# A change to a kernel

A Trainium2 kernel in raw Bass. Each change is traced through the code before it is run; then its result is given, and at the end why.

## The inputs

From the reference program:

~~~python
kernel_name = 'mk_early_fusion_d2_tok_img1024_r4_7502e7'
~~~

The reference program's inputs, by name, type and shape:

~~~text
x: float32 [32, 3, 224, 224]
txt: float32 [32, 77, 256]
L0_tok_W: float32 [768, 256]
L0_attn_Wq: float32 [1024, 256]
L0_attn_Wk: float32 [256, 256]
L0_attn_Wv: float32 [256, 256]
L0_attn_Wo: float32 [256, 1024]
L0_ffn_U1: float32 [256, 64]
L0_ffn_V1: float32 [64, 1024]
L0_ffn_b1: float32 [1024]
L0_ffn_U2: float32 [1024, 64]
L0_ffn_V2: float32 [64, 256]
L0_ffn_b2: float32 [256]
L1_attn_Wq: float32 [16, 256, 16]
L1_attn_Wk: float32 [16, 256, 16]
L1_attn_Wv: float32 [16, 256, 16]
L1_attn_gn_weight: float32 [256]
L1_attn_gn_bias: float32 [256]
L1_attn_Wout: float32 [256, 256]
L1_ffn_gate_w: float32 [256, 8]
L1_ffn_gate_b: float32 [8]
L1_ffn_expert_w: float32 [8, 256, 512]
L1_ffn_expert_b: float32 [8, 512]
L1_ffn_out_w: float32 [512, 256]
L1_ffn_out_b: float32 [256]
~~~

## The kernel

This version passes the check below. Parts that the changes do not touch are left out, as marked.

~~~python
import concourse.bass as bass
import numpy as np
from concourse import mybir
from contextlib import ExitStack
F32 = mybir.dt.float32
F32R = mybir.dt.float32r
U32 = mybir.dt.uint32
ALU = mybir.AluOpType
ACT = mybir.ActivationFunctionType
B, IMG_TOK, TXT_TOK, D = 32, 196, 77, 256
S = IMG_TOK + TXT_TOK
SP = S + 1
P = 128
CH = [(0, 128), (128, 128), (256, S - 256)]
PATCH_F = 768
FK = PATCH_F // P
NH, NKV, HD = 16, 4, 64
CAP = 30.0
D_FF, RANK = 1024, 64
MF = D_FF // P
RP = 8
NE, EH = 8, 512
# ... lines 23 to 26 left out
TW = S + 1 - 256
def build(nc, xT, txt, consts, w, out):
    ctx = ExitStack()
    with ctx:
        def sb(name, shape, dt=F32):
            return ctx.enter_context(nc.sbuf_tensor(name, shape, dt))
        def sem(name):
            return ctx.enter_context(nc.semaphore(name))
# ... lines 35 to 41 left out
        wq = halves("wq", [P, 2, NH * HD])
        wk = halves("wk", [P, 2, 2 * NKV * HD])
        wv = halves("wv", [P, 2, NKV * HD])
        wo = halves("wo", [P, 8, D])
        u1 = halves("u1", [P, 2, P])
        v1 = halves("v1", [P, D_FF])
        rwq = halves("rwq", [P, 2, D])
        rwk = halves("rwk", [P, 2, D])
# ... lines 50 to 57 left out
        wout = sb("wout", [P, 2, D])
# ... lines 59 to 65 left out
        tmask = sb("tmask", [CH[2][1], TW])
# ... lines 67 to 73 left out
        banks = ctx.enter_context(nc.psum_tensor("banks", [P, 8, 512], F32))
        psum = [banks[:, n, :] for n in range(8)]
        S_BANK, O_BANK, D_BANK, Y = psum[0:2], psum[2], psum[3], psum[4:8]
        QKV_BANK = [psum[0], psum[1], Y[0], Y[3]]
        def three(x, w):
            return ((x[0], w[0]), (x[0], w[1]), (x[1], w[0]))
        stage1 = ExitStack()
        with stage1:
            def sb1(name, shape, dt=F32):
                return stage1.enter_context(nc.sbuf_tensor(name, shape, dt))
# ... lines 84 to 119 left out
            def _(sp):
# ... lines 121 to 133 left out
            def _(pool):
# ... lines 135 to 148 left out
            def _(pe):
                pe.wait_ge(w_lo, 1)
                def embed(i, k, reuse):
# ... lines 152 to 156 left out
                    for t, (x, y, f) in enumerate(pairs):
                        mm = nc.tensor.matmul(psum[k][:, 0:D], x[:, k % 2, f, :], y[:, f, :], start=(t == 0), stop=(t == len(pairs) - 1))
# ... lines 159 to 166 left out
                for n in range(2 * NE):
# ... lines 168 to 171 left out
                    for t in range(4):
                        mm = nc.tensor.matmul(psum[n % 4][:, 0:D], ewT[:, e % 2, t, kd * P:(kd + 1) * P], ow[:, t, :],
                                              start=(t == 0), stop=(t == 3))
                    mm.then_inc(fuse_ps, 1)
                for t in range(4):
                    mm = nc.tensor.matmul(psum[4][0:NE, 0:D], ebT[:, t, :], ow[:, t, :], start=(t == 0), stop=(t == 3))
                mm.then_inc(fuse_ps, 1)
            @block.vector
            def _(dve):
# ... lines 181 to 215 left out
            def _(act):
# ... lines 217 to 256 left out
        with stage2:
            def sb2(name, shape, dt=F32):
                return stage2.enter_context(nc.sbuf_tensor(name, shape, dt))
            def sem2(name):
                return stage2.enter_context(nc.semaphore(name))
            h_in = sb2("h_in", [P, 3, D])
            h = sb2("h", [P, 3, D])
            h_out = sb2("h_out", [P, 3, D])
            st = {n: sb2(f"ln_st{n}", [P, 3, 6]) for n in (1, 2, 3)}
            mv = {n: sb2(f"ln_mv{n}", [P, 3, 2]) for n in (1, 2, 3)}
            ve = {n: sb2(f"ln_ve{n}", [P, 3]) for n in (1, 2, 3)}
            rs = {n: sb2(f"ln_rs{n}", [P, 3]) for n in (1, 2, 3)}
            xn = {n: sb2(f"xn{n}", [P, 3, D]) if n == 2 else h_in for n in (1, 2)}
            xt = {n: (sb2(f"xt_hi{n}", [P, 2, SP], F32R), sb2(f"xt_lo{n}", [P, 2, SP], F32R)) for n in (1, 2)}
            xn[3], xt[3] = xn[2], xt[2]
            qt = (sb2("qt_hi", [P, 8, SP], F32R), sb2("qt_lo", [P, 8, SP], F32R))
            kt = (sb2("kt_hi", [P, NKV, SP], F32R), sb2("kt_lo", [P, NKV, SP], F32R))
# ... lines 274 to 280 stand in the diff
            pt = sb2("pt", [P, SP], F32R)
            gelu = sb2("gelu", [P, MF, SP])
            qf = sb2("qf", [P, SP])
            rq = sb2("rq", [P, 2, 2, SP])
            rk = sb2("rk", [P, 2, SP])
            rkt = sb2("rkt", [P, 2, D])
            rv = sb2("rv", [P, 3, RP, 2, 32])
            state = sb2("state", [P, 4, P])
            rs_sb = [sb2("rs_sb", [P, 4, 2, 2, P]),
                     gelu[:, :, :].rearrange("p m t -> p (m t)")[:, 0:16 * P].rearrange("p (r m e q) -> p r m e q", r=4, m=2, e=2)]
            ct = sb2("ct", [P, 2, SP])
            gst = sb2("gst", [P, 2, 6])
            gmv = sb2("gmv", [P, 2, 2])
            gsq = sb2("gsq", [P, 2])
            gm = sb2("gm", [P, 2, 2])
# ... lines 296 to 300 left out
            gms = sb2("gms", [P, 2])
            gbi = sb2("gbi", [P, 2])
            zeroed = sem2("zeroed")
            hin_in = sem2("hin_in")
            h_in_dma = sem2("h_in_dma")
            hout_dma = sem2("hout_dma")
            ln_mv = {n: sem2(f"ln_mv_done{n}") for n in (1, 2, 3)}
            ln_rs = {n: sem2(f"ln_rs_done{n}") for n in (1, 2, 3)}
            xn_done = {n: sem2(f"xn_done{n}") for n in (1, 2, 3)}
            xt_ps = {n: sem2(f"xt_ps{n}") for n in (1, 2, 3)}
            xt_act = {n: sem2(f"xt_act{n}") for n in (1, 2, 3)}
            xt_dve = {n: sem2(f"xt_dve{n}") for n in (1, 2, 3)}
            oproj_ps, att_added = sem2("oproj_ps"), sem2("att_added")
            qkv_ps, qk_hi, qk_lo, v_saved = (sem2(n) for n in ("qkv_ps", "qk_hi", "qk_lo", "v_saved"))
# ... lines 315 to 320 stand in the diff
            qf_ps, qf_saved = sem2("qf_ps"), sem2("qf_saved")
            b2_added, ffo_ps, ffn_added = sem2("b2_added"), sem2("ffo_ps"), sem2("ffn_added")
            rq_ps, rq_saved = sem2("rq_ps"), sem2("rq_saved")
            rk_ps, rk_saved = sem2("rk_ps"), sem2("rk_saved")
            rv_ps, rv_saved = sem2("rv_ps"), sem2("rv_saved")
            rkt_ps, rkt_saved = sem2("rkt_ps"), sem2("rkt_saved")
            state_ps, state_saved = sem2("state_ps"), sem2("state_saved")
            rs_ps, rs_masked = sem2("rs_ps"), sem2("rs_masked")
            rpv_ps, ct_saved = sem2("rpv_ps"), sem2("ct_saved")
            gn_ps, gn_dve, gn_pool, cn_done = sem2("gn_ps"), sem2("gn_dve"), sem2("gn_pool"), sem2("cn_done")
            wo_ps, ret_added = sem2("wo_ps"), sem2("ret_added")
            XT_BANK = {1: 6, 2: 4, 3: 5}
# ... lines 333 to 342 stand in the diff
            def turns(eng, turn):
                turn(0, False, True)
                turn(1, True, True)
# ... lines 346 to 350 left out
            def _(sp):
                def load(dst, n, s):
# ... lines 353 to 355 left out
                    sp.dma_start(dst[:, 0, :], h_img[bass.ds(r, P), :]).then_inc(s, 16)
                    sp.dma_start(dst[0:k, 1, :], h_img[bass.ds(r + P, k), :]).then_inc(s, 16)
                    sp.dma_start(dst[k:P, 1, :], txt[bass.ds(t, P - k), :]).then_inc(s, 16)
                    sp.dma_start(dst[0:CH[2][1], 2, :], txt[bass.ds(t + P - k, CH[2][1]), :]).then_inc(s, 16)
                def turn(i, prev, nxt):
# ... lines 361 to 368 left out
                    else:
                        sp.wait_ge(ret_added, 3 * (i - 1) + 3)
                        store(i - 1)
                def store(n):
                    sp.dma_start(h_ret[bass.ds(n * S, 2 * P), :].rearrange("(c p) d -> p c d", p=P), h_out[:, 0:2, :])\
                        .then_inc(hout_dma, 16)
                    sp.dma_start(h_ret[bass.ds(n * S + 2 * P, CH[2][1]), :], h_out[0:CH[2][1], 2, :]).then_inc(hout_dma, 16)
# ... lines 376 to 379 left out
            def _(pool):
                def ln_pow(n, e):
                    pool.wait_ge(ln_mv[n], 3 * e + 3)
                    nc.gpsimd.tensor_tensor(ve[n][:, :], mv[n][:, :, 1], eps[:, :], ALU.add).then_inc(ln_rs[n], 1)
                    pool.wait_ge(ln_rs[n], 2 * e + 1)
                    nc.gpsimd.tensor_tensor(rs[n][:, :], ve[n][:, :], half[:, :], ALU.pow).then_inc(ln_rs[n], 1)
# ... lines 386 to 402 stand in the diff
                            pool.wait_ge(xn_done[2], 3 * a + 3)
                            nc.gpsimd.tensor_tensor(h[:, 0:2, :], h[:, 0:2, :], b2[:, None, :].to_broadcast([P, 2, D]), ALU.add)\
                                .then_inc(b2_added, 1)
                            nc.gpsimd.tensor_tensor(h[0:CH[2][1], 2, :], h[0:CH[2][1], 2, :], b2[0:CH[2][1], :], ALU.add)\
                                .then_inc(b2_added, 1)
                        if hh == 3 and nxt:
# ... lines 409 to 421 stand in the diff
                        .then_inc(ot_lo, 1)
                pool.wait_ge(zeroed, ZEROED)
                ln_pow(1, 0)
                turns(pool, turn)
            @block.scalar
            def _(act):
                def ln_evac(n, e):
                    act.wait_ge(xt_ps[n], e + 1)
                    nc.scalar.activation(xt[n][0][:, :, 0:S], banks[:, XT_BANK[n]:XT_BANK[n] + 2, 0:S], ACT.Copy).then_inc(xt_act[n], 1)
# ... lines 431 to 449 stand in the diff
                            if hh >= 4:
                                act.wait_ge(pv_ps, NH * i + hh - 3)
                            nc.scalar.activation(probs[:, hh % 4, :], S_BANK[hh % 2][:, 0:420], ACT.Tanh,
# ... lines 453 to 479 stand in the diff
                        for m in range(4 * hh - 8, 4 * hh - 4):
# ... lines 481 to 489 stand in the diff
                                cp = nc.scalar.activation(
# ... lines 491 to 498 stand in the diff
                                             ACT.Copy).then_inc(ct_saved, 1)
                    if hh == 14:
                        act.wait_ge(gn_dve, 12 * a + 12)
                        for m in range(2):
                            nc.scalar.activation(ct[:, m, 0:S], ct[:, m, 0:S], ACT.Identity,
                                                 scale=gsc[:, m:m + 1], bias=gbi[:, m:m + 1]).then_inc(cn_done, 1)
                act.wait_ge(zeroed, ZEROED)
                ln_evac(1, 0)
                turns(act, turn)
            @block.vector
            def _(dve):
                for t in [x[:, :, S:SP].bitcast(F32) for n in (1, 2) for x in xt[n]] + [
                          rv[:, :, :, :, :], mv[1][:, :, :], mv[2][:, :, :], mv[3][:, :, :], ct[:, :, :]]:
                    nc.vector.memset(t, 0.0).then_inc(zeroed, 1)
                nc.vector.memset(v[:, :, :, :], 1.0).then_inc(zeroed, 1)
                def ln_stats(n, e, src):
                    for c, (_, r) in enumerate(CH):
                        nc.vector.bn_stats(st[n][0:r, c, :], src[0:r, c, :])
                    dve.drain()
                    for c, (_, r) in enumerate(CH):
                        nc.vector.bn_aggr(mv[n][0:r, c, :], st[n][0:r, c, :]).then_inc(ln_mv[n], 1)
                def ln_apply(n, e, src):
                    dve.wait_ge(ln_rs[n], 2 * e + 2)
                    for c, (_, r) in enumerate(CH):
                        nc.vector.tensor_scalar(xn[n][0:r, c, :], src[0:r, c, :], mv[n][0:r, c, 0:1], rs[n][0:r, c:c + 1],
                                                ALU.subtract, ALU.mult).then_inc(xn_done[n], 1)
                def ln_evac(n, e):
                    dve.wait_ge(xt_act[n], e + 1)
                    nc.vector.tensor_tensor(xt[n][1][:, :, 0:S], banks[:, XT_BANK[n]:XT_BANK[n] + 2, 0:S],
                                            xt[n][0][:, :, 0:S].bitcast(F32), ALU.subtract).then_inc(xt_dve[n], 1)
# ... lines 529 to 588 stand in the diff
                                nc.vector.tensor_tensor(rq[:, m, e, :], RQ_BANK[m][:, 0:SP], dec_q[:, m, e, :], ALU.mult)\
                                    .then_inc(rq_saved, 1)
# ... lines 591 to 601 stand in the diff
                    for u in RS_AT.get(hh, ()):
                        dve.wait_ge(rs_ps, 9 * a + u + 1)
                        c = u // 4
                        n = CH[c][1]
                        if u == 8:
                            dve.wait_ge(rpv_ps, 3 * a + 1)
                            nc.vector.tensor_tensor(
                                rs_sb[0][0:n].rearrange("p r m e q -> p (r m e) q")[:, :, 0:n], RS_BANK(u)[0:n, 0:16 * n].rearrange("p (h q) -> p h q", q=n),
                                tri[0:n, None, 0:n].to_broadcast([n, NH, n]), ALU.mult).then_inc(rs_masked, 1)
                        else:
# ... lines 612 to 618 stand in the diff
                            nc.vector.bn_stats(gst[:, m, :], ct[:, m, 0:S]).then_inc(gn_dve, 1)
                        dve.drain()
                        for m in range(2):
                            nc.vector.bn_aggr(gmv[:, m, :], gst[:, m, :]).then_inc(gn_dve, 1)
                        dve.wait_ge(gn_dve, g + 4)
# ... lines 624 to 629 stand in the diff
                        nc.vector.tensor_tensor(gmm[:, :], gm[:, :, 0], gm[:, :, 0], ALU.mult).then_inc(gn_dve, 1)
                        dve.wait_ge(gn_dve, g + 8)
                        nc.vector.tensor_tensor(gvar[:, :], gm[:, :, 1], gmm[:, :], ALU.subtract).then_inc(gn_dve, 1)
                        dve.wait_ge(gn_pool, 2 * a + 2)
                        nc.vector.tensor_tensor(gsc[:, :], grs[:, :], gnw[:, :], ALU.mult).then_inc(gn_dve, 1)
                        dve.wait_ge(gn_dve, g + 10)
                        nc.vector.tensor_tensor(gms[:, :], gm[:, :, 0], gsc[:, :], ALU.mult).then_inc(gn_dve, 1)
                        dve.wait_ge(gn_dve, g + 11)
                        nc.vector.tensor_tensor(gbi[:, :], gnb[:, :], gms[:, :], ALU.subtract).then_inc(gn_dve, 1)
                    if hh == 15:
                        if not isinstance(a, int) or a > 0:
                            dve.wait_ge(hout_dma, 32 * a)
                        for c, (_, r) in enumerate(CH):
                            dve.wait_ge(wo_ps, 3 * a + c + 1)
                            nc.vector.tensor_tensor(h_out[0:r, c, :], Y[1 + c][0:r, 0:D], h[0:r, c, :], ALU.add).then_inc(ret_added, 1)
# ... lines 645 to 651 left out
            def _(pe):
                mm = nc.tensor.matmul
                def ln_transpose(n, e):
                    pe.wait_ge(xn_done[n], 3 * e + 3)
                    for k in range(2):
                        for c, (t, r) in enumerate(CH):
                            last = nc.tensor.transpose(psum[XT_BANK[n] + k][:, t:t + r], xn[n][0:r, c, k * P:(k + 1) * P], ident[0:r, 0:r])
                    last.then_inc(xt_ps[n], 1)
                def xt_ready(n, e):
                    pe.wait_ge(xt_dve[n], e + 1)
                def project(dst, pairs):
                    for t, (x, y) in enumerate(pairs):
                        last = mm(dst, x, y, start=(t == 0), stop=(t == len(pairs) - 1))
                    return last
                def features(dst, weight, cols, x):
                    return project(dst, [(w[:, k, cols[0]:cols[1]], y[:, k, :]) for k in range(2) for w, y in three(weight, x)])
                def tokens(dst, x, t, r, weight):
                    return project(dst, [(y[:, k, t:t + r], w[:, k, :]) for k in range(2) for y, w in three(x, weight)])
                def scores(i, hh):
                    g, j, s = hh // 4, hh // 2, 64 * (hh % 2)
# ... lines 672 to 677 stand in the diff
                    g, odd = hh // 4, hh % 2
# ... lines 679 to 685 stand in the diff
                        right = (probs[:, hh % 4, 0:SP], probs[:, hh % 4, SP:420], tail_p[:, hh % 2, hh // 2, :])[c]
                        last = mm(psum[2 + odd][:, t:SP], left, right, start=(c == 0), stop=(c == 2))
                    last.then_inc(pv_ps, 1)
                def turn(i, prev, nxt):
# ... lines 690 to 718 stand in the diff
                            s = 64 * (hh % 2)
                            last = project(psum[2 + hh % 2][0:r, hh // 2 * TW:(hh // 2 + 1) * TW],
# ... lines 721 to 763 stand in the diff
                            else:
                                pe.wait_ge(rk_saved, 2 * a + 1)
                            tokens(RV_BANK[c][0:r, 0:D], xt[3], t, r, rwv).then_inc(rv_ps, 1)
                        for c in range(2):
                            if c == 0:
                                pe.wait_ge(rk_saved, 2 * a + 2)
                            else:
# ... lines 771 to 777 stand in the diff
                            for m in range(2):
                                n = 2 * c + m
                                last = mm(Y[0][:, n * P:(n + 1) * P], rkt[:, c, m * P:(m + 1) * P], heads_of(c, m), start=True, stop=True)
                        last.then_inc(state_ps, 1)
                    for u in RS_AT.get(hh, ()):
# ... lines 783 to 787 left out
                        t, r = CH[c]
                        pairs = [pr + 4 * m for pr in range(4) for m in range(2)] if u == 8 else (u % 4, u % 4 + 4)
                        for n, pr in enumerate(pairs):
                            m, q = pr // 4, 32 * (pr % 4)
                            if n in (2, 4, 6):
                                pe.drain()
# ... lines 794 to 821 stand in the diff
                        pe.wait_ge(state_saved, a + 1)
                    else:
                        pe.wait_ge(ct_saved, 3 * a + c)
                    pe.wait_ge(rs_masked, 9 * a + (4, 8, 9)[c])
                    for m in range(2):
                        o = m * D
                        for cc in range(c):
                            for e in range(2):
                                mm(Y[0][:, o:o + r], state[:, 2 * cc + m, :], rq[:, m, e, t:t + r],
                                   start=(cc == 0 and e == 0), stop=False, skip_group_check=True)
                        for q in range(4):
                            pr = 4 * m + q
                            for e in range(2):
                                last = mm(Y[0][32 * q:32 * q + 32, o:o + r], rv[0:r, c, pr, e, :], rs_sb[c % 2][0:r, q, m, e, 0:r],
                                          start=(c == 0 and e == 0), stop=(e == 1), skip_group_check=True)
                    last.then_inc(rpv_ps, 1)
# ... lines 838 to 841 left out
        with stage3:
            def sb3(name, shape, dt=F32):
                return stage3.enter_context(nc.sbuf_tensor(name, shape, dt))
            def sem3(name):
                return stage3.enter_context(nc.semaphore(name))
# ... lines 847 to 871 left out
            XB, LB, HB, BB, EBK = psum[0], psum[1], psum[2], psum[3], psum[4:8]
# ... lines 873 to 875 left out
            def _(sp):
# ... lines 877 to 889 left out
            def _(pool):
# ... lines 891 to 900 left out
            def _(act):
# ... lines 902 to 923 left out
            def _(dve):
# ... lines 925 to 929 left out
                def normalise(n, k, r):
                    dve.wait_ge(e_rs, 2 * n + 2)
                    nc.vector.tensor_scalar(exn[0:r, k, :], eh[0:r, k, :], emv[0:r, k, 0:1], ers[0:r, k:k + 1],
                                            ALU.subtract, ALU.mult).then_inc(e_xn, 1)
# ... lines 934 to 988 left out
            def _(pe):
                mm = nc.tensor.matmul
                def turn_x(n, k, r):
                    pe.wait_ge(e_xn, n + 1)
                    for kk in range(2):
                        last = nc.tensor.transpose(XB[:, kk * P:kk * P + r], exn[0:r, k, kk * P:(kk + 1) * P], ident[0:r, 0:r])
                    last.then_inc(ext_ps, 1)
                def logits(n, k, r):
# ... lines 997 to 999 left out
                    for t, (x, g, kk) in enumerate(terms):
                        last = mm(LB[0:r, 0:NE], x[:, k, kk, 0:r], g[:, kk, :], start=(t == 0), stop=(t == 7))
# ... lines 1002 to 1007 left out
                def experts(n, k, r, q):
# ... lines 1009 to 1011 left out
                    for t, (x, g, kk) in enumerate(terms):
                        last = mm(EBK[q][0:r, :], x[:, k, kk, 0:r], g[:, kk, 2 * q:2 * q + 2, :], start=(t == 0), stop=(t == 5))
# ... lines 1014 to 1049 left out
        "wq": tiles(g["L0_attn_Wq"].T), "wk": tiles(np.concatenate([wkT, wkT], 2).reshape(D, 2 * NKV * HD)),
        "wv": tiles(g["L0_attn_Wv"].T), "wo": tiles(g["L0_attn_Wo"].T),
# ... lines 1052 to 1054 left out
        "rwq": tiles(heads(g["L1_attn_Wq"])), "rwk": tiles(heads(g["L1_attn_Wk"])), "rwv": tiles(heads(g["L1_attn_Wv"])),
        "gnw": g["L1_attn_gn_weight"].reshape(2, P).T, "gnb": g["L1_attn_gn_bias"].reshape(2, P).T,
        "wout": tiles(g["L1_attn_Wout"]), "gate_w": tiles(g["L1_ffn_gate_w"]),
# ... lines 1058 to 1094 left out
~~~

## The check

Each version is built for the chip and then run in the instruction-level simulator with its race detector on. The run must end, and the outputs must be finite and agree with the reference within bounds. A version can fail by a data race, a semaphore race, a deadlock, NaN or inf, wrong values, a read of memory that it has not written, or a refusal by the build. The simulator fills memory that was never written with NaN and refuses most reads of bytes that still belong to an earlier tile. The race detector takes semaphore waits and drains, with what follows from them, as order. Queue order serves between TensorE's matmuls and transposes, except in the row-tile case below; on another engine it does not order a compute instruction's write after an earlier compute instruction's read, whatever the distance. It also counts as data races, when nothing orders them, two engines on one PSUM bank and 32-partition quadrant, reads included; two matmuls from different row tiles of one tiling mode into one bank and quadrant; and two Pool instructions in which different Q7 cores both read or both write the same 16 partitions, the cores being counted from each operand's start partition. A wait on an engine's compute instruction covers its earlier compute instructions. Most reads of SBUF or PSUM bytes last written under another tensor's name are refused, padding included.

## Change 1, to the kernel above

~~~diff
--- before.py
+++ after.py
@@ -274,7 +274,7 @@
             v = sb2("v", [P, 3, 2 * NKV + 1, HD])
             probs = sb2("probs", [P, 4, 420])
             tail_p = sb2("tail_p", [CH[2][1], 2, NH // 2, TW])
-            den = sb2("den", [P, SP])
+            den = sb2("den", [P, 2, SP])
             ot_f = sb2("ot_f", [P, 2, SP])
             ot = (sb2("ot_hi", [P, 8, SP], F32R), sb2("ot_lo", [P, 8, SP], F32R))
             pt_hi = sb2("pt_hi", [P, SP], F32R)
@@ -315,6 +315,7 @@
             tail_ps, tail_act, tail_done = sem2("tail_ps"), sem2("tail_act"), sem2("tail_done")
             score_ps, cap_done, exp_done, prob_done = (sem2(n) for n in ("score_ps", "cap_done", "exp_done", "prob_done"))
             pv_ps, den_saved, inv_done = sem2("pv_ps"), sem2("den_saved"), sem2("inv_done")
+            pv_saved = sem2("pv_saved")
             ot_done, ot_hi, ot_lo = sem2("ot_done"), sem2("ot_hi_done"), sem2("ot_lo_done")
             p_ps, p_hi, p_saved = sem2("p_ps"), sem2("p_hi"), sem2("p_saved")
             ff_ps, gelu_done = sem2("ff_ps"), sem2("gelu_done")
@@ -333,10 +334,10 @@
             RV_BANK = (Y[3], Y[0], Y[1])
             def qkv_bank(u):
                 return QKV_BANK[u % 4]
-            OP_BANK = (Y[1], Y[2], Y[0])
+            OP_BANK = (Y[1][:, 0:D], Y[2][:, 0:D], psum[2][:, 0:D])
             ZEROED = 10
             RQ_BANK, RK_BANK, RKT_BANK = (Y[3], Y[0]), (Y[1], Y[2]), (Y[2], Y[3])
-            RS_AT = {9: (0, 1), 10: (2, 3), 11: (4, 5), 12: (6, 7, 8)}
+            RS_AT = {8: (0, 1), 9: (2, 3), 10: (4, 5), 11: (6, 7, 8)}
             def RS_BANK(u):
                 return Y[1 + u % 3]
             block = stage2.enter_context(nc.Block())
@@ -386,17 +387,19 @@
                 def turn(i, prev, nxt):
                     a = i - 1
                     if prev:
+                        attention_lo(a, 7)
                         ln_pow(2, a)
-                    if nxt is not None:
-                        pool.wait_ge(tail_act, 2 * i + 2)
-                        nc.gpsimd.tensor_tensor(tail_p[:, :, :, :].rearrange("p e h q -> p (e h) q"),
-                                                tail_p[:, :, :, :].rearrange("p e h q -> p (e h) q"),
-                                                tmask[:, None, :].to_broadcast([CH[2][1], NH, TW]), ALU.mult).then_inc(tail_done, 1)
                     for hh in range(NH):
                         if nxt is not None:
                             pool.wait_ge(exp_done, NH * i + hh + 1)
                             nc.gpsimd.tensor_tensor(probs[:, hh % 4, 0:W0], probs[:, hh % 4, 0:W0], pmask[:, :], ALU.mult)\
                                 .then_inc(prob_done, 1)
+                            if hh == 0:
+                                pool.wait_ge(tail_act, 2 * i + 2)
+                                nc.gpsimd.tensor_tensor(tail_p[:, :, :, :].rearrange("p e h q -> p (e h) q"),
+                                                        tail_p[:, :, :, :].rearrange("p e h q -> p (e h) q"),
+                                                        tmask[:, None, :].to_broadcast([CH[2][1], NH, TW]), ALU.mult)\
+                                    .then_inc(tail_done, 1)
                             if hh % 2 and hh >= 3:
                                 attention_lo(i, hh // 2 - 1)
                         if hh == 1 and prev:
@@ -409,13 +412,11 @@
                             ln_pow(1, i + 1)
                         if hh == 5 and prev:
                             ln_pow(3, a)
-                        if hh == 14 and prev:
+                        if hh == 13 and prev:
                             pool.wait_ge(gn_dve, 12 * a + 9)
                             nc.gpsimd.tensor_tensor(gve[:, :], gvar[:, :], eps[:, 0:2], ALU.add).then_inc(gn_pool, 1)
                             pool.wait_ge(gn_pool, 2 * a + 1)
                             nc.gpsimd.tensor_tensor(grs[:, :], gve[:, :], half[:, 0:2], ALU.pow).then_inc(gn_pool, 1)
-                    if nxt is not None:
-                        attention_lo(i, 7)
                 def attention_lo(i, j):
                     pool.wait_ge(ot_hi, 8 * i + j + 1)
                     nc.gpsimd.tensor_tensor(ot[1][:, j, :], ot_f[:, j % 2, :], ot[0][:, j, :].bitcast(F32), ALU.subtract)\
@@ -431,19 +432,19 @@
                 def turn(i, prev, nxt):
                     a = i - 1
                     if nxt is not None:
-                        for u in range(12):
+                        for u in range(15):
                             act.wait_ge(qkv_ps, 15 * i + u + 1)
-                            dst = qt[0][:, u, :] if u < 8 else kt[0][:, u - 8, :]
-                            nc.scalar.activation(dst, qkv_bank(u)[:, 0:SP], ACT.Copy).then_inc(qk_hi, 1)
-                        for c, (_, r) in enumerate(CH):
-                            act.wait_ge(qkv_ps, 15 * i + 13 + c)
-                            nc.scalar.activation(v[0:r, c, 1::2, :], qkv_bank(12 + c)[0:r, 0:NKV * HD].rearrange("p (g d) -> p g d", g=NKV),
-                                                 ACT.Copy).then_inc(v_saved, 1)
-                        act.wait_ge(tail_ps, i + 1)
-                        nc.scalar.activation(tail_p[:, :, :, :], banks[0:CH[2][1], 2:4, 0:NH // 2 * TW].rearrange("p e (h q) -> p e h q", q=TW),
-                                             ACT.Tanh, scale=HD ** -0.5 / CAP).then_inc(tail_act, 1)
-                        act.wait_ge(tail_act, 2 * i + 1)
-                        nc.scalar.activation(tail_p[:, :, :, :], tail_p[:, :, :, :], ACT.Exp, scale=CAP).then_inc(tail_act, 1)
+                            if 8 <= u < 11:
+                                r = CH[u - 8][1]
+                                nc.scalar.activation(v[0:r, u - 8, 1::2, :], qkv_bank(u)[0:r, 0:NKV * HD].rearrange("p (g d) -> p g d", g=NKV),
+                                                     ACT.Copy).then_inc(v_saved, 1)
+                            else:
+                                dst = qt[0][:, u, :] if u < 8 else kt[0][:, u - 11, :]
+                                nc.scalar.activation(dst, qkv_bank(u)[:, 0:SP], ACT.Copy).then_inc(qk_hi, 1)
+                            if u == 3 and prev:
+                                attention_hi(a, 7)
+                    else:
+                        attention_hi(a, 7)
                     for hh in range(NH):
                         if nxt is not None:
                             act.wait_ge(score_ps, NH * i + hh + 1)
@@ -453,27 +454,37 @@
                                                  scale=HD ** -0.5 / CAP).then_inc(cap_done, 1)
                             act.wait_ge(cap_done, NH * i + hh + 1)
                             nc.scalar.activation(probs[:, hh % 4, :], probs[:, hh % 4, :], ACT.Exp, scale=CAP).then_inc(exp_done, 1)
-                            if hh % 2 == 0 and hh:
-                                denominators(i, hh // 2 - 1)
+                            if hh == 0:
+                                act.wait_ge(tail_ps, i + 1)
+                                nc.scalar.activation(tail_p[:, :, :, :], banks[0:CH[2][1], 2:4, 0:NH // 2 * TW].rearrange("p e (h q) -> p e h q", q=TW),
+                                                     ACT.Tanh, scale=HD ** -0.5 / CAP).then_inc(tail_act, 1)
+                                act.wait_ge(tail_act, 2 * i + 1)
+                                nc.scalar.activation(tail_p[:, :, :, :], tail_p[:, :, :, :], ACT.Exp, scale=CAP).then_inc(tail_act, 1)
+                            elif hh % 2 == 0:
+                                pair_out(i, hh // 2 - 1)
                             if hh % 2 and hh >= 3:
                                 attention_hi(i, hh // 2 - 1)
                         if prev:
                             rest(hh, a)
-                        if hh == 6 and nxt:
+                        if hh == 5 and nxt:
                             ln_evac(1, i + 1)
                     if nxt is not None:
-                        denominators(i, 7)
-                        attention_hi(i, 7)
-                def denominators(i, j):
+                        pair_out(i, 7)
+                def pair_out(i, j):
                     act.wait_ge(pv_ps, NH * i + 2 * j + 2)
-                    nc.scalar.activation(den[0:64, :], O_BANK[64:128, 0:SP], ACT.Copy)
-                    nc.scalar.activation(den[64:128, :], D_BANK[0:64, 0:SP], ACT.Copy).then_inc(den_saved, 1)
+                    if j >= 2 or not isinstance(i, int) or i > 0:
+                        act.wait_ge(ot_lo, 8 * i + j - 1)
+                    nc.scalar.activation(den[0:64, j % 2, :], O_BANK[64:128, 0:SP], ACT.Copy)
+                    nc.scalar.activation(den[64:128, j % 2, :], D_BANK[0:64, 0:SP], ACT.Copy).then_inc(den_saved, 1)
+                    nc.scalar.activation(ot_f[0:64, j % 2, :], O_BANK[0:64, 0:SP], ACT.Copy)
+                    nc.scalar.activation(ot_f[64:128, j % 2, :], D_BANK[64:128, 0:SP], ACT.Copy).then_inc(pv_saved, 1)
                 def attention_hi(i, j):
                     act.wait_ge(ot_done, 8 * i + j + 1)
                     nc.scalar.activation(ot[0][:, j, :], ot_f[:, j % 2, :], ACT.Copy).then_inc(ot_hi, 1)
                 def rest(hh, a):
+                    if hh == 0:
+                        ln_evac(2, a)
                     if hh == 1:
-                        ln_evac(2, a)
                         act.wait_ge(p_ps, a + 1)
                         nc.scalar.activation(pt_hi[:, :], Y[2][:, 0:SP], ACT.Copy).then_inc(p_hi, 1)
                     if hh in (2, 3):
@@ -481,9 +492,9 @@
                             act.wait_ge(ff_ps, MF * a + m + 1)
                             nc.scalar.activation(gelu[:, m, :], Y[(3 + m) % 4][:, 0:SP], ACT.Gelu_apprx_tanh,
                                                  bias=b1[:, m:m + 1]).then_inc(gelu_done, 1)
+                    if hh == 6:
+                        ln_evac(3, a)
                     if hh == 7:
-                        ln_evac(3, a)
-                    if hh == 8:
                         for c, (_, n) in enumerate(CH):
                             act.wait_ge(rv_ps, 3 * a + c + 1)
                             for e in range(2):
@@ -491,8 +502,8 @@
                                     rv[0:n, c, :, e, 16 * e:16 * e + 16],
                                     RV_BANK[c][0:n, 0:D].rearrange("p (r e d) -> p r e d", e=2, d=16)[:, :, e, :], ACT.Copy)
                             cp.then_inc(rv_saved, 1)
-                    if hh in (11, 12, 13):
-                        c = hh - 11
+                    if hh in (10, 11, 12):
+                        c = hh - 10
                         t, n = CH[c]
                         act.wait_ge(rpv_ps, 3 * a + c + 1)
                         nc.scalar.activation(ct[:, :, t:t + n], Y[0][:, :].rearrange("p (m q) -> p m q", m=2)[:, :, 0:n],
@@ -529,60 +540,70 @@
                 def turn(i, prev, nxt):
                     a = i - 1
                     if nxt is not None:
-                        for u in range(12):
+                        for u in range(8):
                             dve.wait_ge(qk_hi, 12 * i + u + 1)
-                            n, t = (u, qt) if u < 8 else (u - 8, kt)
-                            nc.vector.tensor_tensor(t[1][:, n, :], qkv_bank(u)[:, 0:SP], t[0][:, n, :].bitcast(F32), ALU.subtract)\
+                            nc.vector.tensor_tensor(qt[1][:, u, :], qkv_bank(u)[:, 0:SP], qt[0][:, u, :].bitcast(F32), ALU.subtract)\
                                 .then_inc(qk_lo, 1)
                     if prev:
                         dve.wait_ge(h_in_dma, 64 * a + 64)
                         for c, (_, r) in enumerate(CH):
                             dve.wait_ge(oproj_ps, 3 * a + c + 1)
-                            nc.vector.tensor_tensor(h[0:r, c, :], OP_BANK[c][0:r, 0:D], h[0:r, c, :], ALU.add).then_inc(att_added, 1)
+                            nc.vector.tensor_tensor(h[0:r, c, :], OP_BANK[c][0:r, :], h[0:r, c, :], ALU.add).then_inc(att_added, 1)
                         dve.wait_ge(att_added, 3 * a + 3)
                         ln_stats(2, a, h)
+                    if nxt is not None:
+                        for u in range(4):
+                            dve.wait_ge(qk_hi, 12 * i + u + 9)
+                            nc.vector.tensor_tensor(kt[1][:, u, :], qkv_bank(11 + u)[:, 0:SP], kt[0][:, u, :].bitcast(F32), ALU.subtract)\
+                                .then_inc(qk_lo, 1)
+                    if prev:
                         ln_apply(2, a, h)
                     for hh in range(NH):
                         if prev:
-                            rest(hh, a)
+                            rest_first(hh, a)
+                        if nxt is not None and hh % 2 == 0 and hh:
+                            normalise(i, hh // 2 - 1)
                         if nxt:
                             if hh == 3:
                                 dve.wait_ge(hin_in, 64 * (i + 1) + 64)
                                 ln_stats(1, i + 1, h_in)
                             if hh == 4:
                                 ln_apply(1, i + 1, h_in)
-                            if hh == 6:
+                            if hh == 5:
                                 ln_evac(1, i + 1)
-                        if nxt is not None and hh % 2:
-                            j = hh // 2
-                            dve.wait_ge(den_saved, 8 * i + j + 1)
-                            nc.vector.reciprocal(den[:, :], den[:, :]).then_inc(inv_done, 1)
-                            if j >= 2:
-                                dve.wait_ge(ot_lo, 8 * i + j - 1)
-                            dve.wait_ge(inv_done, 8 * i + j + 1)
-                            nc.vector.tensor_tensor(ot_f[0:64, j % 2, :], O_BANK[0:64, 0:SP], den[0:64, :], ALU.mult)
-                            nc.vector.tensor_tensor(ot_f[64:128, j % 2, :], D_BANK[64:128, 0:SP], den[64:128, :], ALU.mult)\
-                                .then_inc(ot_done, 1)
+                        if prev:
+                            rest(hh, a)
+                    if nxt is not None:
+                        normalise(i, 7)
+                def normalise(i, j):
+                    dve.wait_ge(den_saved, 8 * i + j + 1)
+                    nc.vector.reciprocal(den[:, j % 2, :], den[:, j % 2, :]).then_inc(inv_done, 1)
+                    dve.wait_ge(pv_saved, 8 * i + j + 1)
+                    dve.wait_ge(inv_done, 8 * i + j + 1)
+                    nc.vector.tensor_tensor(ot_f[:, j % 2, :], ot_f[:, j % 2, :], den[:, j % 2, :], ALU.mult).then_inc(ot_done, 1)
+                def rest_first(hh, a):
+                    if hh == 0:
+                        ln_evac(2, a)
+                    if hh == 4:
+                        dve.wait_ge(qf_ps, a + 1)
+                        nc.vector.tensor_copy(qf[:, :], Y[3][:, 0:SP]).then_inc(qf_saved, 1)
+                    if hh == 6:
+                        ln_evac(3, a)
                 def rest(hh, a):
                     if hh == 1:
-                        ln_evac(2, a)
                         dve.wait_ge(p_hi, a + 1)
                         nc.vector.scalar_tensor_tensor(out=pt[:, :], in0=pt_hi[:, :].bitcast(F32), scalar=lower[:, 0:1],
                                                        in1=Y[2][:, 0:SP], op0=ALU.mult, op1=ALU.add).then_inc(p_saved, 1)
                     if hh == 4:
-                        dve.wait_ge(qf_ps, a + 1)
-                        nc.vector.tensor_copy(qf[:, :], Y[3][:, 0:SP]).then_inc(qf_saved, 1)
-                    if hh == 5:
                         dve.wait_ge(b2_added, 2 * a + 2)
                         for c, (_, r) in enumerate(CH):
                             dve.wait_ge(ffo_ps, 3 * a + c + 1)
                             nc.vector.tensor_tensor(h[0:r, c, :], Y[c][0:r, 0:D], h[0:r, c, :], ALU.add).then_inc(ffn_added, 1)
                         dve.wait_ge(ffn_added, 3 * a + 3)
                         ln_stats(3, a, h)
-                    if hh == 6:
+                    if hh == 5:
                         ln_apply(3, a, h)
                     if hh == 7:
-                        ln_evac(3, a)
                         for m in range(2):
                             dve.wait_ge(rq_ps, 2 * a + m + 1)
                             for e in range(2):
@@ -591,11 +612,10 @@
                         for m in range(2):
                             dve.wait_ge(rk_ps, 2 * a + m + 1)
                             nc.vector.tensor_tensor(rk[:, m, :], RK_BANK[m][:, 0:SP], dec_k[:, m, :], ALU.mult).then_inc(rk_saved, 1)
-                    if hh == 8:
                         for c in range(2):
                             dve.wait_ge(rkt_ps, 2 * a + c + 1)
                             nc.vector.tensor_tensor(rkt[:, c, :], RKT_BANK[c][:, 0:D], dec_kt[:, c, :], ALU.mult).then_inc(rkt_saved, 1)
-                    if hh == 9:
+                    if hh == 8:
                         dve.wait_ge(state_ps, a + 1)
                         nc.vector.tensor_tensor(state[:, :, :], Y[0][:, :].rearrange("p (n q) -> p n q", n=4),
                                                 blockdiag[:, None, :].to_broadcast([P, 4, P]), ALU.mult).then_inc(state_saved, 1)
@@ -612,7 +632,7 @@
                             nc.vector.tensor_tensor(
                                 rs_sb[c][:, u % 4, :, :, :], RS_BANK(u)[:, :].rearrange("p (m e q) -> p m e q", m=2, e=2),
                                 tri[:, None, None, :].to_broadcast([P, 2, 2, P]), ALU.mult).then_inc(rs_masked, 1)
-                    if hh == 14:
+                    if hh == 12:
                         g = 12 * a
                         dve.wait_ge(ct_saved, 3 * a + 3)
                         for m in range(2):
@@ -624,6 +644,8 @@
                         nc.vector.tensor_tensor(gsq[:, :], gmv[:, :, 0], gmv[:, :, 0], ALU.mult).then_inc(gn_dve, 1)
                         dve.wait_ge(gn_dve, g + 5)
                         nc.vector.tensor_tensor(gmv[:, :, 1], gsq[:, :], gmv[:, :, 1], ALU.add).then_inc(gn_dve, 1)
+                    if hh == 13:
+                        g = 12 * a
                         dve.wait_ge(gn_ps, a + 1)
                         nc.vector.tensor_copy(gm[:, :, :], Y[0][:, 0:4].rearrange("p (m s) -> p m s", m=2)).then_inc(gn_dve, 1)
                         dve.wait_ge(gn_dve, g + 7)
@@ -672,6 +694,8 @@
                     if hh >= 2:
                         pe.wait_ge(cap_done, NH * i + hh - 1)
                     project(S_BANK[hh % 2][:, 0:SP], [(k[s:s + 64, g, 0:P], q[s:s + 64, j, :]) for k, q in three(kt, qt)])
+                    if hh == 0:
+                        pe.wait_ge(qk_lo, 12 * i + 12)
                     project(S_BANK[hh % 2][:, SP:420], [(k[s:s + 64, g, P:2 * P], q[s:s + 64, j, P:SP]) for k, q in three(kt, qt)])\
                         .then_inc(score_ps, 1)
                 def weighted(i, hh):
@@ -679,7 +703,7 @@
                     if hh == 0:
                         pe.wait_ge(tail_done, i + 1)
                     elif not odd:
-                        pe.wait_ge(ot_done, 8 * i + hh // 2)
+                        pe.wait_ge(pv_saved, 8 * i + hh // 2)
                     pe.wait_ge(prob_done, NH * i + hh + 1)
                     for c, (t, r) in enumerate(CH):
                         left = v[0:r, c, 2 * g + 1 - odd:2 * g + 3 - odd, :]
@@ -690,29 +714,19 @@
                     a = i - 1
                     if nxt is not None:
                         xt_ready(1, i)
-                        for u in range(15):
-                            if u >= 4:
-                                pe.wait_ge(qk_lo, 12 * i + u - 3)
-                            if u == 2 and (not isinstance(i, int) or i > 1):
-                                pe.wait_ge(ret_added, 3 * a)
-                            if u < 8:
-                                last = features(qkv_bank(u)[:, 0:SP], wq, (u * P, (u + 1) * P), xt[1])
-                            elif u < 12:
-                                last = features(qkv_bank(u)[:, 0:SP], wk, ((u - 8) * P, (u - 7) * P), xt[1])
-                            else:
-                                t, r = CH[u - 12]
-                                last = tokens(qkv_bank(u)[0:r, 0:NKV * HD], xt[1], t, r, wv)
-                            last.then_inc(qkv_ps, 1)
-                        pe.wait_ge(qk_lo, 12 * i + 12)
-                        pe.wait_ge(v_saved, 3 * i + 3)
+                        for u in range(8):
+                            unit(i, u, a)
                     if prev:
                         pe.wait_ge(ot_lo, 8 * a + 8)
                         if nxt is None:
                             pe.wait_ge(ret_added, 3 * a)
                         for c, (t, r) in enumerate(CH):
-                            project(OP_BANK[c][0:r, 0:D], [(o[:, j, t:t + r], w[:, j, :]) for j in range(8) for o, w in three(ot, wo)])\
+                            project(OP_BANK[c][0:r, :], [(o[:, j, t:t + r], w[:, j, :]) for j in range(8) for o, w in three(ot, wo)])\
                                 .then_inc(oproj_ps, 1)
                     if nxt is not None:
+                        for u in range(8, 15):
+                            unit(i, u, a)
+                        pe.wait_ge(qk_lo, 12 * i + 10)
                         scores(i, 0)
                         t, r = CH[2]
                         for hh in range(NH):
@@ -721,43 +735,76 @@
                                            [(k[s:s + 64, hh // 4, t:t + r], q[s:s + 64, hh // 2, t:SP]) for k, q in three(kt, qt)])
                         last.then_inc(tail_ps, 1)
                     for hh in range(NH):
+                        if prev:
+                            before(hh, a, nxt)
+                        if hh == 5 and nxt:
+                            if prev:
+                                pe.wait_ge(ffn_added, 3 * a + 3)
+                            ln_transpose(1, i + 1)
                         if nxt is not None and hh < NH - 1:
                             scores(i, hh + 1)
                         if prev:
                             rest(hh, a)
-                        if hh == 6 and nxt:
-                            if prev:
-                                pe.wait_ge(ffn_added, 3 * a + 3)
-                            ln_transpose(1, i + 1)
-                        if hh == 7 and prev:
-                            if nxt:
-                                xt_ready(1, i + 1)
-                            retention_in(a)
                         if nxt is not None:
                             weighted(i, hh)
-                def rest(hh, a):
-                    if hh == 1:
+                        if prev:
+                            after(hh, a)
+                def unit(i, u, a):
+                    if 4 <= u < 12:
+                        pe.wait_ge(qk_lo, 12 * i + u - 3)
+                    elif u >= 12:
+                        pe.wait_ge(v_saved, 3 * i + u - 11)
+                    if u == 2 and (not isinstance(i, int) or i > 1):
+                        pe.wait_ge(ret_added, 3 * a)
+                    if u < 8:
+                        last = features(qkv_bank(u)[:, 0:SP], wq, (u * P, (u + 1) * P), xt[1])
+                    elif u < 11:
+                        t, r = CH[u - 8]
+                        last = tokens(qkv_bank(u)[0:r, 0:NKV * HD], xt[1], t, r, wv)
+                    else:
+                        last = features(qkv_bank(u)[:, 0:SP], wk, ((u - 11) * P, (u - 10) * P), xt[1])
+                    last.then_inc(qkv_ps, 1)
+                def before(hh, a, nxt):
+                    if hh == 0:
                         ln_transpose(2, a)
+                    if hh == 6:
+                        if nxt:
+                            xt_ready(1, a + 2)
+                        ln_transpose(3, a)
+                def after(hh, a):
+                    if hh == 0:
                         xt_ready(2, a)
                         features(Y[2][:, 0:SP], u1, (0, P), xt[2]).then_inc(p_ps, 1)
-                    if hh in (2, 3):
-                        if hh == 2:
-                            pe.wait_ge(p_saved, a + 1)
-                        for m in range(4 * hh - 8, 4 * hh - 4):
-                            if m >= 4:
-                                pe.wait_ge(gelu_done, MF * a + m - 3)
-                            project(Y[(3 + m) % 4][:, 0:SP], [(w[:, m * P:(m + 1) * P], pt[:, :]) for w in v1]).then_inc(ff_ps, 1)
-                    if hh == 4:
+                    if hh == 3:
                         pe.wait_ge(gelu_done, MF * a + MF)
                         for m in range(MF):
                             s = 64 * (m % 2)
                             last = mm(Y[3][s:s + 64, 0:SP], u2[:, m, :], gelu[:, m, :], start=(m < 2), stop=(m >= MF - 2))
                         last.then_inc(qf_ps, 1)
-                    if hh == 5:
+                    if hh == 6:
+                        xt_ready(3, a)
+                        for bank, weight, s in ((RQ_BANK, rwq, rq_ps), (RK_BANK, rwk, rk_ps)):
+                            for m in range(2):
+                                features(bank[m][:, 0:SP], weight, (m * P, (m + 1) * P), xt[3]).then_inc(s, 1)
+                    if hh == 14:
+                        pe.wait_ge(cn_done, 2 * a + 2)
+                        for c, (t, r) in enumerate(CH):
+                            for m in range(2):
+                                last = mm(Y[1 + c][0:r, 0:D], ct[:, m, t:t + r], wout[:, m, :], start=(m == 0), stop=(m == 1))
+                            last.then_inc(wo_ps, 1)
+                def rest(hh, a):
+                    if hh in (1, 2):
+                        if hh == 1:
+                            pe.wait_ge(p_saved, a + 1)
+                        for m in range(4 * hh - 4, 4 * hh):
+                            if m >= 4:
+                                pe.wait_ge(gelu_done, MF * a + m - 3)
+                            project(Y[(3 + m) % 4][:, 0:SP], [(w[:, m * P:(m + 1) * P], pt[:, :]) for w in v1]).then_inc(ff_ps, 1)
+                    if hh == 4:
                         pe.wait_ge(qf_saved, a + 1)
                         for c, (t, r) in enumerate(CH):
                             mm(Y[c][0:r, 0:D], qf[:, t:t + r], v2[:, :], start=True, stop=True).then_inc(ffo_ps, 1)
-                    if hh == 8:
+                    if hh == 7:
                         for c, (t, r) in enumerate(CH):
                             if c < 2:
                                 pe.wait_ge(rq_saved, 4 * a + 2 * c + 2)
@@ -771,7 +818,7 @@
                                 pe.wait_ge(rv_saved, 3 * a + 1)
                             t, r = CH[c]
                             tokens(RKT_BANK[c][0:r, 0:D], xt[3], t, r, rwk).then_inc(rkt_ps, 1)
-                    if hh == 9:
+                    if hh == 8:
                         pe.wait_ge(rkt_saved, 2 * a + 2)
                         pe.wait_ge(rv_saved, 3 * a + 3)
                         for c in range(2):
@@ -794,28 +841,16 @@
                             last = mm(RS_BANK(u)[0:r, 2 * r * n:2 * r * (n + 1)].rearrange("p (e q) -> p e q", e=2),
                                       rk[q:q + 32, m, t:t + r], rq[q:q + 32, m, :, t:t + r], start=True, stop=True)
                         last.then_inc(rs_ps, 1)
-                    if hh in (11, 12, 13):
-                        retained(hh - 11, a)
-                    if hh == 14:
+                    if hh in (10, 11, 12):
+                        retained(hh - 10, a)
+                    if hh == 13:
                         pe.wait_ge(ct_saved, 3 * a + 3)
                         pe.wait_ge(gn_dve, 12 * a + 6)
                         mm(Y[0][:, 0:4], headavg[:, :], gmv[:, :, :].rearrange("p m s -> p (m s)"), start=True, stop=True)\
                             .then_inc(gn_ps, 1)
-                    if hh == 15:
-                        pe.wait_ge(cn_done, 2 * a + 2)
-                        for c, (t, r) in enumerate(CH):
-                            for m in range(2):
-                                last = mm(Y[1 + c][0:r, 0:D], ct[:, m, t:t + r], wout[:, m, :], start=(m == 0), stop=(m == 1))
-                            last.then_inc(wo_ps, 1)
                 def heads_of(c, m):
                     full = rv[:, c, 4 * m:4 * m + 4, :, :].rearrange("p r e d -> p r (e d)")
                     return bass.AP(full.tensor, full.offset, [list(full.ap[0]), [64, 4], [48, 2], [1, 16]])
-                def retention_in(a):
-                    ln_transpose(3, a)
-                    xt_ready(3, a)
-                    for bank, weight, s in ((RQ_BANK, rwq, rq_ps), (RK_BANK, rwk, rk_ps)):
-                        for m in range(2):
-                            features(bank[m][:, 0:SP], weight, (m * P, (m + 1) * P), xt[3]).then_inc(s, 1)
                 def retained(c, a):
                     t, r = CH[c]
                     if c == 0:
~~~

### Trace

1. The hunks in order.
- `den` becomes `[P, 2, SP]`, +1096 bytes per partition. New semaphore `pv_saved`.
- `OP_BANK[2]` moves from `Y[0]` to `psum[2]`. `RS_AT` moves one head earlier.
- Pool: `attention_lo(a, 7)` opens the next turn; the tail mask follows head 0's mask; the group-norm part moves to 13.
- ACT: units become 8 q, 3 v, 4 k; `attention_hi(a, 7)` sits after unit 3; tail tanh/exp sit in head 0; `pair_out` copies denominators and values to SBUF; `rest` is earlier.
- DVE: k low parts follow the residual add; `normalise` works in SBUF; `rest_first` is new.
- PE: `scores` waits are split; `weighted` waits on `pv_saved`; `unit`, `before`, `after` are new, with the output projection between units 7 and 8.

2. Can the added space or semaphore be refused? SBUF declarations are left out, so no total can be formed; growth is small. One name among the 256 hardware semaphores on the core, of which some are reserved, is slight.

3. Unit banks are 0,1,4,7 repeating. For i=1: units 4..7 wait `qk_lo` 13..16, the reads of units 0..3. Unit 8 (v, bank 0) waits 17, unit 9 waits 18, unit 10 waits 19, unit 11 (k, bank 7) waits 20, the read of unit 7. Units 12, 13, 14 (banks 0, 1, 4) wait `v_saved` 4, 5, 6, the reads of units 8, 9, 10. ACT raises `qk_hi` to 20 with q and 21..24 with k; DVE waits `12 * i + u + 9`, 21..24, on `qkv_bank(11 + u)`. Counts and banks agree.

4. Does the postponed pair 7 close a cycle? PE needs `ot_lo` 8a+8 after unit 7. Pool gives it after `ot_hi`; ACT gives that after unit 3 and `ot_done` 8a+8; DVE issued `normalise(a, 7)` at the end of the previous turn. ACT needs only `qkv_ps` of units 0..3, already issued. DVE's eight q low parts need ACT units 4..7, which follow. DVE then waits `oproj_ps`, and its k parts come later; units 8..11 need only q low parts. No cycle. In the closing turn ACT runs `attention_hi(a, 7)` from the else branch.

5. May the projection use `psum[2]`? Its last reader was `pair_out(a, 7)`, whose `pv_saved` leads through `ot_done`, `ot_hi` and `ot_lo` to PE. The next PE writer is the tail scores. DVE reads the projection before its k low parts, and PE waits `qk_lo` 12i+10, then 12i+12, before the tails. A wait on an engine's compute instruction covers its earlier compute instructions, so the bank is free. Banks 5 and 6 were last read for `ret_added`, waited at unit 2 from i=2 on, or before the projection in the final turn. At i=1 no retention has run; bank 6's transpose is closed by `xt_ready(1, 1)`.

6. `scores(i, 0)` writes bank 0 after `qk_lo` 12i+10, the reads of unit 12, k group 1. It needs only k group 0, count 9. Bank 1 held unit 13, count 11; the later wait on 12 comes before `scores(i, 1)`. The tails need all groups and also follow 12. Bank 4 (unit 14) is free for `ln_transpose(2, a)` by the same wait.

7. Head 0: ACT waits `score_ps`, then `tail_ps`, both issued by PE before any wait on ACT's tails. Pool masks `probs` first, then waits `tail_act` 2i+2; PE's `weighted(i, 0)` waits `tail_done`, so banks 2 and 3 have been read. The next tail write over `tail_p` is after PE's readers by `tail_ps`.

8. Slots of `pair_out`. For i=1, j=0 waits `ot_lo` 7: pair 6 of turn 0, last in slot 0. j=1 waits 8: pair 7. j=2 waits 9: pair 0. j=7 waits 14: pair 5. At i=0, j=0 and 1 have no predecessor. Does `ot_lo` also cover `den` and ACT's own read of `ot_f`? Pool waited `ot_hi`, ACT's reader, which waited `ot_done`, DVE's last reader of `den`. All old readers are ordered. Pool supplies `attention_lo(i, j-2)` at head 2j-1, while ACT asks at head 2j+2.

9. The values: even heads leave values in O rows 0:64 and ones in 64:128; odd heads the reverse in D. `pair_out` fills both halves of `den` and `ot_f` accordingly. `normalise` waits `den_saved`, then `pv_saved` and `inv_done`. The Trainium skill's VectorE page says the automatic DRAIN after every DVE op does not make a same-engine read after write safe; the `inv_done` wait supplies it. Both inputs start at partition 0, so the different-quadrant hazard is absent. `weighted(i, 2)` waits `pv_saved` 8i+1, after both banks are copied.

10. Heads 0 to 4 of the previous image. ACT and DVE evacuate ln 2 at 0, PE projects into bank 6, and `p_saved` precedes ff units in banks 7,4,5,6. Units 4..7 wait for `gelu_done` 1..4; ACT provides those at head 2 after `pair_out(i, 0)`, whose `pv_ps` 2 came from PE's head 1. `after(3)` waits all eight; DVE copies qf in `rest_first(4)`, before `rest(4)` waits `ffo_ps`. PE emits ffo in `rest(4)` after `qf_saved`. Putting the copy first avoids a cycle.

11. Heads 5 to 7. PE waits `ffn_added`, then transposes ln 1 into banks 6,7; qf and ffo reads are over. ACT evacuates at 5, DVE at 5, then `rest(5)` gives xn 3. PE's `before(6)` waits for ln 1's evacuation and writes banks 5,6. Is ACT's ln 3 evacuation waiting on DVE's `normalise(i, 2)`? ACT's `pair_out(i, 2)` needs only `pv_ps` and `ot_lo` 8i+1; DVE evacuates before it normalises. It closes. RQ in 7,4 and RK in 5,6 follow `xt_ready(3)`. At 7 DVE saves rq and rk before waiting `rkt_ps`; PE needs `rv_saved` 1, given by ACT's head 7 after rv.

12. Heads 8 to 12. State follows `rkt_saved` and `rv_saved`, freeing 4..7. RS goes 0,1; 2,3; 4,5; 6,7,8; the bank waits of RS lie in left-out lines, but order and counts are unchanged. `retained(0)` at 10 has masks 0..3; at 11 DVE can mask unit 8 since `rpv_ps` 3a+1 was raised at 10. `retained(1)` needs `rs_masked` 9a+8, which DVE gives without PE's `weighted(11)`. `retained(2)` at 12 gets `rs_masked` 9a+9 and `ct_saved` 3a+2.

13. Heads 12 to 15. `gn_dve` reaches 6 at 12, PE averages at 13, DVE reaches 9, Pool at 13 gives `gn_pool` 2, DVE reaches 12, ACT uses it at 14. Is Pool held up by `attention_lo(i, 5)`? It needs ACT head 13 and `ot_done` 6, from DVE's `normalise(i, 5)` before `rest(12)`. It closes. `after(14)` waits `cn_done` after `weighted(14)`, so ACT's pair 6 is not blocked, and DVE reads wo at 15.

14. No fault follows from the printed lines. The riskiest new access is ACT's overwrite of `ot_f` and `den` in `pair_out`, closed by `act.wait_ge(ot_lo, 8 * i + j - 1)`; next is the projection in `psum[2]`, closed by DVE's order before `qk_lo`. Remaining doubt lies in unseen waits and space. The forecast is a pass.

Verdict before the run: it passes the check (chance of passing: 84 in 100).

### Result

The version passed the check.

## Why change 1 passed

A near version failed with a data race:

~~~text
PsumBankConflict: PSUM bank conflict (core 0): DVE READ(banks) and the earlier PE WRITE(banks) both use PSUM bank 6, partitions 0-31, and nothing orders them: the earlier instruction is PE instruction #1360 and engine DVE is only synchronized with PE instructions through #1340.
Prior Instruction I-3848 :  PE Matmult out=[dt.float32@banks_set+3328:[[4096, 17], [1, 256]]] in=[dt.float32r@wo_lo_set+1536:[[2048, 128], [1, 256]], dt.float32r@ot_hi_set+1900:[[2192, 128], [1, 17]]] start_tensor_calc=False stop_tensor_calc=False tile_size=(128, 32) tile_position=(0, 0) 
[cut]
~~~

From that version to this one:

~~~diff
--- before.py
+++ after.py
@@ -335,5 +335,5 @@
             def qkv_bank(u):
                 return QKV_BANK[u % 4]
-            OP_BANK = (Y[1][:, 0:D], Y[2][:, 0:D], Y[2][:, D:2 * D])
+            OP_BANK = (Y[1][:, 0:D], Y[2][:, 0:D], psum[2][:, 0:D])
             ZEROED = 10
             RQ_BANK, RK_BANK, RKT_BANK = (Y[3], Y[0]), (Y[1], Y[2]), (Y[2], Y[3])
~~~

The change could most easily have broken at the third output-projection chunk. `OP_BANK = (Y[1][:, 0:D], Y[2][:, 0:D], psum[2][:, 0:D])` gives the chunks banks 5, 6 and 2. DVE waits only for `oproj_ps` 3a+c+1 before reading chunk c, so PE may already be writing the next chunk.

The near version kept chunk 2 in `Y[2][:, D:2 * D]`. In its message PE writes at offset 3328 = 6*512 + 256: bank 6, columns from 256, 17 partitions. That is chunk 2. The DVE read of bank 6 is likely chunk 1, released one increment too early to cover that write. Disjoint columns do not help. The rule, from the message and the Trainium skill's PSUM page, is one engine at a time per bank and 32-partition quadrant.

Bank 2 is free at that point. `pair_out(a, 7)` is its last reader, and `pv_saved`, `ot_done`, `ot_hi` and `ot_lo` lead to `pe.wait_ge(ot_lo, 8 * a + 8)`. DVE reads chunk 2 before its k low parts, and PE waits for `qk_lo` 12i+12 before the tails write bank 2. The old third bank, `Y[0]`, now holds q unit 6, with no `qk_lo` wait for it before the projection; keeping it there was not run.

On a chip. No chip run of this version is shown, and a pass in the simulator leaves that open.

The trace in hindsight. The forecast was right. Step 5 decided it for bank 2: old reader, `ot_lo` chain, next writer. It tested reuse over time but never asked whether DVE can read one projection chunk while PE writes the next, the fault of the near version; nor did it say why `Y[0]` had to be given up. The recounted values hold: 1096 bytes, `ot_lo` 7, 8, 9 and 14, `gn_dve` 6, 9 and 12. Steps 2 and 12 rested partly on left-out lines, the SBUF total and the RS bank waits. The pass settles both doubts for the simulator check.

To carry over. When matmul outputs move between PSUM banks and a reader is released after each chunk, check that the next chunk's write lies in another bank or quadrant or waits for that read, besides checking the new bank's old reader and next writer.
